# A change to a kernel

A Trainium2 kernel in raw Bass. Each change is traced through the code before it is run; then its result is given, and at the end why.

## The inputs

From the reference program:

~~~python
kernel_name = 'mk_decoder_preln_d1_seqx_r8_ec7f9f'
~~~

The reference program's inputs, by name, type and shape:

~~~text
x: float32 [32, 64, 256]
ctx_1024: float32 [32, 64, 128]
L0_attn_wq: float32 [256, 256]
L0_attn_wk: float32 [256, 256]
L0_attn_wv: float32 [256, 256]
L0_attn_wo: float32 [256, 256]
L0_attn_gq: float32 [256]
L0_attn_gk: float32 [256]
L0_attn_gv: float32 [256]
L0_attn_go: float32 [256]
L0_xattn_Wq: float32 [256, 2048]
L0_xattn_Wk: float32 [128, 2048]
L0_xattn_Wv: float32 [128, 2048]
L0_xattn_Wo: float32 [2048, 256]
L0_xattn_gq: float32 [128]
L0_xattn_gk: float32 [128]
L0_ffn_router_w: float32 [8, 256]
L0_ffn_gate_w: float32 [8, 688, 256]
L0_ffn_up_w: float32 [8, 688, 256]
L0_ffn_down_w: float32 [8, 256, 688]
~~~

## The kernel

This version passes the check below. Parts that the changes do not touch are left out, as marked.

~~~python
import concourse.bass as bass
from concourse import mybir
from contextlib import ExitStack
import math
F32 = mybir.dt.float32
F16 = mybir.dt.float16
BF16 = mybir.dt.bfloat16
I32 = mybir.dt.int32
U32 = mybir.dt.uint32
U16 = mybir.dt.uint16
ALU = mybir.AluOpType
ACT = mybir.ActivationFunctionType
AX = mybir.AxisListType
B, S, C = 32, 64, 256
# ... lines 15 to 27 left out
        self.engine, self.semaphore, self.count = engine, semaphore, 0
# ... lines 29 to 49 left out
PIECE = 512
NPIECE = NE * EC // PIECE
H2, D2, CC = 16, 128, 128
NG, GT = 4, 4
# ... lines 54 to 58 left out
SPLIT = H2 * D2 // 2
# ... lines 60 to 62 left out
def attention(nc, sem, dram, x_sb, cst, ao, hT, wq, wk, wvo, cT, ck):
# ... lines 64 to 66 left out
    with ctx:
# ... lines 68 to 95 left out
        sp = [sb(f"sp{i}", [P, H1, S], F32) for i in range(2)]
# ... lines 97 to 118 left out
        raw = [sb(f"a_raw{i}", [P, SPLIT], F32) for i in range(2)]
# ... lines 120 to 123 left out
        in_x = [sem(f"x_loaded{i}") for i in range(4)]
        raw_in = [sem(f"a_raw_in{i}") for i in range(2)]
        in_w, in_c, in_g, in_vo = sem("w_loaded"), sem("const_loaded"), sem("g_loaded"), sem("wv_wo_loaded")
        step, act_step = sem("a_dve_step"), sem("a_act_step")
        id_ready, pad_zero, stats_ready, norm_ready, floor_ready = (sem("a_" + n) for n in ("id_ready", "pad_zero", "stats_ready", "norm_ready", "floor_ready"))
        wabs_ready, wsum_ready, w_rounded, w_ready = (sem("a_" + n) for n in ("wabs_ready", "wsum_ready", "w_rounded", "w_ready"))
        u_done, sc_done, yq_done, z_done, kd_done, t_done, zT_done = (sem("a_" + n) for n in ("u_done", "sc_done", "yq_done", "z_done", "kd_done", "t_done", "zT_done"))
        q_done, k_done, v_done, qf_done, kf_done, vb_done = (sem("a_" + n) for n in ("q_done", "k_done", "v_done", "qf_done", "kf_done", "vb_done"))
        rows_done, s_done, mx_done, sub_done, exp_done, p_done, pT_done, o_done, rden_done, ao_done = (
            sem("a_" + n) for n in ("rows_done", "s_done", "mx_done", "sub_done", "exp_done", "p_done", "pT_done", "o_done", "rden_done", "ao_done"))
        ug_done, sq_done, rms_done, so_done, yo_done, zo_done, zt_done, zoT_done, wo_done = (
            sem("a_" + n) for n in ("ug_done", "sq_done", "rms_done", "so_done", "yo_done", "zo_done", "zt_done", "zoT_done", "wo_done"))
        x_done, st_done, rs_done, h_done, hh_done, hl_done, ht_done, hT_done = (
            sem("a_" + n) for n in ("x_done", "st_done", "rs_done", "h_done", "hh_done", "hl_done", "ht_done", "hT_done"))
        high_done, up_done, low_done, vo_done, vo_high, vo_low = (sem("a_" + n) for n in ("high_done", "up_done", "low_done", "vo_done", "vo_high", "vo_low"))
        half = SPLIT
        splits = [(dram["wq2"][k * P:(k + 1) * P, i * half:(i + 1) * half], wq[:, 0, k, i * half:(i + 1) * half], wq[:, 1, k, i * half:(i + 1) * half], W_UP, 1) for k in range(NCH) for i in range(2)]
        splits += [(dram["wk2"][:, i * half:(i + 1) * half], wk[:, 0, i * half:(i + 1) * half], wk[:, 1, i * half:(i + 1) * half], W_UP, 1) for i in range(2)]
        splits += [(dram["ctxT"][:, i * half:(i + 1) * half], cT[:, 2 * i:2 * i + 2, 0], cT[:, 2 * i:2 * i + 2, 1], CTX_UP, 2) for i in range(2)]
        splits += [(dram["ctx"][:, i * half:(i + 1) * half], ck[:, 0, 4 * i:4 * i + 4, :], ck[:, 1, 4 * i:4 * i + 4, :], CTX_UP, 4) for i in range(2)]
# ... lines 144 to 146 left out
        def pair(t, lag):
            j, rest = divmod(t - lag, 2)
            return j if rest == 0 and 0 <= j < NPAIRS else None
# ... lines 150 to 153 left out
        with nc.Block() as block:
            @block.sync
            def _(sp_):
                xv = dram["x"].rearrange("(t a) s c -> (a s) t c", a=2)
                for i in range(4):
                    sp_.dma_start(x_sb[:, 4 * i:4 * i + 4, :], xv[:, 4 * i:4 * i + 4, :]).then_inc(in_x[i], 16)
                    if i == 0:
                        sp_.dma_start(cst[:, :], dram["consts"]).then_inc(in_c, 16)
                for n in range(NSPLIT):
                    need(sp_, low_done, n - 1)
                    sp_.dma_start(raw[n % 2][:, :], splits[n][0]).then_inc(raw_in[n % 2], 16)
                    if n == 1:
                        sp_.dma_start(wvT_raw[:, :, :], dram["wvT"].rearrange("d (h c) -> d h c", c=CC)).then_inc(in_vo, 16)
                        sp_.dma_start(wo2_raw[:, :, :], dram["wo2"].rearrange("(h d) o -> d h o", d=D2)).then_inc(in_vo, 16)
            @block.gpsimd
            def _(pool):
# ... lines 170 to 182 left out
                def split_low(n):
                    pool.wait_ge(up_done, n + 1)
                    parts = splits[n][4]
                    nc.gpsimd.tensor_tensor(splits[n][2], raw[n % 2][:, :].rearrange("p (a n) -> p a n", a=parts) if parts > 1 else raw[n % 2][:, :], splits[n][1], ALU.subtract).then_inc(low_done, 1)
                for t in steps:
                    if pair(t, 2) is not None:
                        gained(pair(t, 2))
                    if pair(t, 7) is not None:
# ... lines 191 to 196 left out
            def _(act):
                for j, n in enumerate("qkvo"):
                    act.dma_start(w_raw[:, j * NCH:(j + 1) * NCH, :], dram["w" + n].rearrange("(k p) o -> p k o", p=P)).then_inc(in_w, 16)
                for j, n in enumerate("qkvo"):
                    act.dma_start(gains[:, j, :], dram["g" + n].partition_broadcast(P)).then_inc(in_g, 16)
# ... lines 202 to 223 left out
                def turned(i):
                    act.wait_ge(t_done, i + 1)
                    need(act, k_done, i - 1)
# ... lines 227 to 238 left out
                def exponent(i):
                    act.wait_ge(sub_done, i + 1)
                    nc.scalar.activation(sp[i % 2][:, :, :], sp[i % 2][:, :, :], ACT.Exp, scale=deq[:, i, 0:1]).then_inc(exp_done, 1)
# ... lines 242 to 245 left out
                def squares(j):
                    act.wait_ge(ao_done, 2 * j + 2)
                    for a in range(2):
                        need(act, sq_done, 2 * j + a)
                        nc.scalar.activation(junk[:, :], ao2[j % 2][:, a, :], ACT.Square, accum_out=ssq[:, j, a:a + 1]).then_inc(sq_done, 1)
                    act.wait_ge(sq_done, 2 * j + 2)
# ... lines 252 to 270 left out
                def split_high(n):
                    act.wait_ge(raw_in[n % 2], (n // 2 + 1) * 16)
                    src, high, low, up, parts = splits[n]
                    part = raw[n % 2][:, :].rearrange("p (a n) -> p a n", a=parts) if parts > 1 else raw[n % 2][:, :]
# ... lines 275 to 279 left out
                for t in steps:
                    if pair(t, 2) is not None:
                        squares(pair(t, 2))
                    if pair(t, 4) is not None:
# ... lines 284 to 286 left out
                    if pair(t, 2) is not None:
# ... lines 288 to 300 left out
                    if pair(t, 3) is not None:
# ... lines 302 to 304 left out
                    if pair(t, 6) is not None:
# ... lines 306 to 308 left out
            def _(dve):
# ... lines 310 to 358 left out
                def keys(i):
                    dve.wait_ge(k_done, i + 1)
# ... lines 361 to 363 left out
                def shifted(i):
# ... lines 365 to 369 left out
                    nc.vector.tensor_tensor(sp[i % 2][:, :, :], scores, mx[i % 2][:, :].unsqueeze(2).to_broadcast([P, H1, S]), ALU.subtract).then_inc(sub_done, 1)
                def outputs(i):
# ... lines 372 to 376 left out
                    need(dve, sq_done, 2 * (j - 1))
# ... lines 378 to 421 left out
                for t in steps:
                    if tile(t + 4):
                        front(t + 4)
                    if pair(t, 5) is not None:
                        residual(pair(t, 5))
                    if pair(t, 8) is not None:
                        turned_hidden(pair(t, 8))
                    if pair(t, 2) is not None:
# ... lines 430 to 434 left out
                    if pair(t, 3) is not None:
                        out_scale(pair(t, 3))
                    if pair(t, 6) is not None:
# ... lines 438 to 442 left out
                    if pair(t, 3) is not None:
                        out_integers(pair(t, 3))
                    if pair(t, 6) is not None:
                        hidden(pair(t, 6))
            @block.tensor
            def _(pe):
# ... lines 449 to 453 left out
                def turn_probs(i, part):
                    pe.wait_ge(exp_done, i + 1)
                    need(pe, pT_done, 2 * i + part)
                    for n in range(8):
                        for b in range(2):
                            rows = slice(S * b, S * b + S)
                            last = nc.tensor.matmul(pt[rows, n * S:(n + 1) * S], sp[i % 2][rows, 8 * part + n, :], cst[rows, IDENT + S * b:IDENT + S * b + S], start=True, stop=True)
# ... lines 461 to 477 left out
                def project(i):
                    pe.wait_ge(zT_done, 2 * i + 2)
                    for j, (bank, free, done) in enumerate(((qb, qf_done, q_done), (kb, kf_done, k_done))):
# ... lines 481 to 531 left out
                    need(pe, x_done, 2 * passed(t - 1, 5))
                    for a in range(2):
                        for l in range(2):
                            for k in range(NCH):
                                n = (a * 2 + l) * NCH + k
                                last = nc.tensor.transpose(g2[:, :].bitcast(F16)[:, n * P:(n + 1) * P], hp[:, a, l, k * P:(k + 1) * P], identh[:, :])
                    last.then_inc(ht_done, 1)
                def value_weights(t, n):
                    pe.wait_ge(in_vo, 32)
                    need(pe, ao_done, tiles(t))
                    need(pe, vo_low, n)
                    for i in range(2):
                        last = nc.tensor.matmul(g1[:, i * C:(i + 1) * C], wvT_raw[:, 2 * n + i, :], wo2_raw[:, 2 * n + i, :], start=True, stop=True)
                    last.then_inc(vo_done, 1)
                for t in steps:
                    if tile(t):
                        turn_probs(t, 0)
                    if pair(t, 8) is not None:
                        turn_hidden(t, pair(t, 8))
                    if pair(t, 2) is not None:
                        value_weights(t, pair(t, 2))
                    if pair(t, 4) is not None:
                        turn_out(t, pair(t, 4))
                    if pair(t, 5) is not None:
                        project_out(t, pair(t, 5))
                    if tile(t + 1):
                        scores(t + 1)
                    if tile(t):
                        turn_probs(t, 1)
                    if tile(t + 2):
                        project(t + 2)
                        values(t, t + 2)
                    if tile(t + 3):
                        turn(t, t + 3)
                    if tile(t):
                        outputs(t, t)
SCORE_SCALE = D2 ** 0.5 / (H_UP * W_UP * W_UP)
NU = H2 // 2
NPAIR = NG * NU
NHEAD = NG * H2
AHEAD = NU + 1
RW = GT * S
HB = H2 // 2
TAIL = NPAIR - NU
TERMS = ((0, 0), (0, 1), (1, 0))
def cross_attention(nc, sem, over, dram, x_sb, cst, ao, hT, wq, wk, wvo, cT, ck):
    ctx = ExitStack()
    sb = lambda n, s, d: ctx.enter_context(nc.sbuf_tensor(n, s, d))
    pb = lambda n, s, d: ctx.enter_context(nc.psum_tensor(n, s, d))
    with ctx:
        q_hl = sb("q_hl", [P, 2, 2 * AHEAD, GN], F16)
        k_hl = sb("k_hl", [P, 2, 2 * AHEAD, GN], F16)
        rec_k = ao[:, :, :]
        rec_q = sb("rec_q", [P, GT, 32], F32)
        logs = sb("x_logs", [P, 2, P], F32)
        kc = sb("x_kc", [P, P], F32)
        gains = sb("x_gains", [P, 5], F32)
        sqq = [sb(f"sqq{i}", [P, GN], F32) for i in range(2)]
        sqk = [sb(f"sqk{i}", [P, GN], F32) for i in range(2)]
        sc = [sb(f"x_sc{i}", [P, 2 * GT, S], F32) for i in range(2)]
        pf = sb("x_pf", [P, 2 * GT, S], F32)
        mx = [sb(f"x_mx{i}", [P, 2 * GT], F32) for i in range(2)]
        den = [sb(f"x_den{i}", [P, 2 * GT], F32) for i in range(2)]
        rden = [sb(f"x_rden{i}", [P, 2 * GT], F32) for i in range(2)]
        p_hl = [sb(f"x_p{i}", [P, 2, GN], F16) for i in range(2)]
        pT = sb("x_pT", [P, 2, 2, 2, P], F16)
        o_hl = [sb(f"x_o{i}", [P, 2, GN], F16) for i in range(2)]
        identh = sb("x_identh", [P, P], F16)
        qk = pb("xbank_qk", [P, 2, 512], F32)
        bank_q, bank_k = qk[:, 0], qk[:, 1]
        bank_s, bank_n = (pb(f"xbank_{n}", [P, 512], F32) for n in ("s", "n"))
        ob = pb("xbank_o", [P, 2, 512], F32)
        acc = [pb(f"xbank_a{i}", [P, 512], F32) for i in range(2)]
        g_in, g_ready = sem("x_gains_in"), sem("x_gain_ready")
        q_done, k_done, sq_done, ss_done, hq_done, lq_done, hk_done, lk_done = (sem("x_" + n) for n in ("q_done", "k_done", "sq_done", "ss_done", "hq_done", "lq_done", "hk_done", "lk_done"))
        log_done, kc_done, kc_saved, turned, rq_done, rqk_done = (sem("x_" + n) for n in ("log_done", "kc_done", "kc_saved", "turned", "rq_done", "rqk_done"))
        rk_in = [sem(f"x_rk_in{u}") for u in range(NU)]
        s_done, s_read, mx_done, sub_done, exp_done, sum_done, den_done, rden_done = (sem("x_" + n) for n in ("s_done", "s_read", "mx_done", "sub_done", "exp_done", "sum_done", "den_done", "rden_done"))
        pf_done, ph_done, pl_done, t_done, pT_done = (sem("x_" + n) for n in ("pf_done", "ph_done", "pl_done", "t_done", "pT_done"))
        o_done, oh_done, ol_done, acc_done, x_done = (sem("x_" + n) for n in ("o_done", "oh_done", "ol_done", "acc_done", "x_done"))
# ... lines 612 to 618 stand in the diff
        early = 2 * (-first_step)
        def piece(i):
            return 0 <= i < NPIECE
        def piece_at(N, r):
# ... lines 623 to 629 stand in the diff
                return late[:, (2 + r) * PIECE:(3 + r) * PIECE].bitcast(F16).rearrange("p (l n) -> p l n", l=2)
            return pair_own[:, :, :] if r else cT[:, 0]
        def pair(n):
            return 0 <= n < NPAIR
        def head(h):
            return 0 <= h < NHEAD
        def slot(h):
            return h % (2 * AHEAD)
        def batch(N):
            b, rest = divmod(N + AHEAD - HB // 2, HB // 2)
            return b if rest == 0 and 0 <= b < NHEAD // HB else None
        def ob_of(h):
            return qk if h >= 2 * TAIL - 1 and h % 2 else ob
        def bank_of(n):
            return bank_s if n <= TAIL else bank_n
        def query_bank(h):
            return acc[0][:, :] if h < H2 and h % 2 else bank_q
        def key_bank(h):
            return acc[1][:, :] if h < H2 and h % 2 else bank_k
        def banks_free(h):
            return h if h > H2 else h - 1
        nc.clear_and_free_semaphores(over)
        with nc.Block() as block:
            @block.sync
            def _(sp):
                sp.dma_start(gains[:, 0:1], dram["gq2"].rearrange("(p a) -> p a", a=1)).then_inc(g_in, 16)
                sp.dma_start(gains[:, 1:2], dram["gk2"].rearrange("(p a) -> p a", a=1)).then_inc(g_in, 16)
                def piece_load(i):
# ... lines 658 to 669 stand in the diff
                    for t in range(GT):
                        sp.dma_start(dram["key_norms"][g % 2].rearrange("b h t s -> t h b s")[t, first:first + HB],
                                     kc[32 * t + first:32 * t + first + HB, :].rearrange("h (b s) -> h b s", b=2)).then_inc(kc_saved, 16)
                def key_norms_in(b, part):
                    g, first = b * HB // H2, b * HB % H2
                    sp.wait_ge(kc_saved, (b + 1) * GT * 16)
                    if g:
                        sp.wait_ge(s_read, (b * HB - H2 + HB) // 2)
                    if b == 1:
                        for r in range(2):
                            sp.wait_ge(pair_out[r], early // 2 * 16)
                    for u in range(first // 2 + 2 * part, first // 2 + 2 * part + 2):
# ... lines 682 to 689 stand in the diff
                            piece_save(piece_at(N, r))
                    if batch(N) is not None:
                        key_norms_out(batch(N))
                    for part in range(2):
                        if batch(N - 1 - part) is not None:
                            key_norms_in(batch(N - 1 - part), part)
                for r in range(2):
                    sp.wait_ge(pair_out[r], (NPIECE + 1 - r) // 2 * 16)
            @block.gpsimd
            def _(pool):
                def both_norms(n):
                    g, u = n // NU, n % NU
                    pool.wait_ge(rq_done, 2 * n // HB + 1)
                    pool.wait_ge(rk_in[u], (g + 1) * 32)
                    rk = rec_k[:, 2 * u:2 * u + 2, :].rearrange("p h (t s) -> p h t s", s=S)
                    rq = rec_q[:, :, 2 * u:2 * u + 2].rearrange("p t h -> p h t").unsqueeze(3).to_broadcast([P, 2, GT, S])
                    nc.gpsimd.tensor_tensor(rk, rk, rq, ALU.mult).then_inc(rqk_done, 1)
                def quotient(n):
                    pool.wait_ge(rden_done, n + 1)
                    if n:
                        pool.wait_ge(ph_done, n)
                        pool.wait_ge(pl_done, n)
                    nc.gpsimd.tensor_tensor(pf[:, :, :], sc[n % 2][:, :, :], rden[n % 2][:, :].unsqueeze(2).to_broadcast([P, 2 * GT, S]), ALU.mult).then_inc(pf_done, 1)
                def quotient_low(n):
                    pool.wait_ge(ph_done, n + 1)
                    pool.wait_ge(pf_done, n + 1)
                    nc.gpsimd.tensor_tensor(p_hl[n % 2][:, 1, :], pf[:, :, :].rearrange("p a s -> p (a s)"), p_hl[n % 2][:, 0, :], ALU.subtract).then_inc(pl_done, 1)
                def piece_low(i):
                    pool.wait_ge(high_done, i + 1)
                    nc.gpsimd.tensor_scalar(raw(i), raw(i), W_UP, None, ALU.mult).then_inc(up_done, 1)
                    pool.wait_ge(up_done, i // 2 + 1)
                    nc.gpsimd.tensor_tensor(halves(i)[:, 1, :], raw(i), halves(i)[:, 0, :], ALU.subtract).then_inc(low_odd, 1)
                for N in steps:
                    n = N + 1
                    if piece(piece_at(N, 1)):
                        piece_low(piece_at(N, 1))
                    if N < TAIL:
                        if pair(n):
                            quotient(n)
                        if pair(n + 1):
                            both_norms(n + 1)
                        if pair(n):
                            quotient_low(n)
                    if N == TAIL - 1:
                        both_norms(n + 2)
                        quotient(n + 1)
                        quotient_low(n + 1)
                    if N >= TAIL and pair(n + 1):
                        if pair(n + 2):
                            both_norms(n + 2)
                        quotient(n + 1)
                        quotient_low(n + 1)
            @block.scalar
            def _(act):
                def query(h):
                    act.wait_ge(q_done, h + 1)
                    if h >= 2:
                        act.wait_ge(ss_done, h - 1)
                    nc.scalar.activation(sqq[h % 2][:, :], query_bank(h), ACT.Square, scale=1.0 / (H_UP * W_UP)).then_inc(sq_done, 1)
                    nc.scalar.copy(q_hl[:, 0, slot(h), :], query_bank(h)).then_inc(hq_done, 1)
                def key(h):
                    act.wait_ge(k_done, h + 1)
                    if h >= 2:
                        act.wait_ge(ss_done, h - 1)
                    nc.scalar.activation(sqk[h % 2][:, :], key_bank(h), ACT.Square, scale=1.0 / (CTX_UP * W_UP)).then_inc(sq_done, 1)
                def out_high(h):
                    act.wait_ge(o_done, h + 1)
                    nc.scalar.mul(o_hl[h % 2][:, 0, :].rearrange("p (b n) -> p b n", b=2), ob_of(h)[:, :, 0:RW], 1.0 / P_UP).then_inc(oh_done, 1)
                def norm_logs(b):
                    act.wait_ge(ss_done, (b + 1) * HB)
                    nc.scalar.activation(logs[:, :, :], bank_n[:, 0:2 * P].rearrange("p (a n) -> p a n", a=2), ACT.Ln, bias=gains[:, 3:4]).then_inc(log_done, 1)
                    act.wait_ge(log_done, b + 1)
                    if b:
                        act.wait_ge(kc_saved, b * GT * 16)
                    nc.scalar.activation(kc[:, :], logs[:, 1, :], ACT.Exp, scale=-0.5).then_inc(kc_done, 1)
                def query_norms(b):
                    g, first = b * HB // H2, b * HB % H2
                    act.wait_ge(turned, b + 1)
                    if g:
                        act.wait_ge(rqk_done, (b * HB - H2 + HB) // 2)
                    nc.scalar.activation(rec_q[:, :, first:first + HB], bank_n[:, 2 * P:3 * P].rearrange("p (t h) -> p t h", t=GT)[:, :, first:first + HB],
                                         ACT.Exp, scale=-0.5, bias=gains[:, 4:5]).then_inc(rq_done, 1)
                def turned_copy(n):
                    act.wait_ge(t_done, n + 1)
                    nc.scalar.copy(pT[:, :, :, :, :].rearrange("p e l a n -> p (e l a n)"), bank_s[:, :].bitcast(F16)).then_inc(pT_done, 1)
                def exponent(n):
                    act.wait_ge(sub_done, n + 1)
                    nc.scalar.activation(sc[n % 2][:, :, :], sc[n % 2][:, :, :], ACT.Exp).then_inc(exp_done, 1)
                def quotient_high(n):
                    act.wait_ge(pf_done, n + 1)
# ... lines 780 to 786 stand in the diff
                nc.scalar.preload_act_table_set("natural_log_exp_and_others")
                act.wait_ge(g_ready, 4)
                for N in steps:
                    n, m = N + 1, N + AHEAD
                    if piece(piece_at(N, 0)):
                        piece_high(piece_at(N, 0))
                    if head(2 * N - 1):
                        out_high(2 * N - 1)
                    if piece(piece_at(N, 1)):
                        piece_high(piece_at(N, 1))
                    if N >= TAIL:
                        if pair(N):
                            turned_copy(N)
                        if pair(n):
                            quotient_high(n)
                        if pair(N):
                            out_high(2 * N)
                        if pair(n + 1):
                            exponent(n + 1)
                        continue
                    if batch(N) is not None:
                        norm_logs(batch(N))
                    if pair(m):
                        query(2 * m)
                    if batch(N) is not None:
                        query_norms(batch(N))
                    if pair(N):
                        turned_copy(N)
                    if pair(n):
                        exponent(n)
                    if pair(m):
                        key(2 * m)
                    if pair(N):
                        out_high(2 * N)
                    if pair(m):
                        query(2 * m + 1)
                    if pair(n):
                        quotient_high(n)
                    if pair(m):
                        key(2 * m + 1)
                    if N == TAIL - 1:
                        exponent(n + 1)
            @block.vector
            def _(dve):
                dve.wait_ge(g_in, 32)
                nc.vector.scalar_tensor_tensor(out=gains[:, 2:3], in0=gains[:, 0:1], scalar=1.0 / CTX_UP, in1=gains[:, 1:2], op0=ALU.mult, op1=ALU.mult).then_inc(g_ready, 1)
                nc.vector.tensor_copy(identh[:, :], cst[:, IDENT:IDENT + P]).then_inc(g_ready, 1)
                nc.vector.memset(gains[:, 3:4], D2 * LN_EPS).then_inc(g_ready, 1)
                nc.vector.memset(gains[:, 4:5], math.log(SCORE_SCALE)).then_inc(g_ready, 1)
                dve.wait_ge(g_ready, 4)
                def query_low(h):
# ... lines 838 to 844 stand in the diff
                def out_low(h):
                    dve.wait_ge(oh_done, h + 1)
                    nc.vector.scalar_tensor_tensor(out=o_hl[h % 2][:, 1, :].rearrange("p (b n) -> p b n", b=2), in0=ob_of(h)[:, :, 0:RW], scalar=1.0 / P_UP,
                                                   in1=o_hl[h % 2][:, 0, :].rearrange("p (b n) -> p b n", b=2), op0=ALU.mult, op1=ALU.subtract).then_inc(ol_done, 1)
                def shifted(n):
                    r = n % 2
                    dve.wait_ge(s_done, n + 1)
                    dve.wait_ge(rqk_done, n + 1)
                    if n >= 2:
                        dve.wait_ge(pf_done, n - 1)
                    u = n % NU
                    nc.vector.tensor_tensor(sc[r][:, :, :].rearrange("p a s -> p (a s)"), bank_of(n)[:, :], rec_k[:, 2 * u:2 * u + 2, :].rearrange("p h c -> p (h c)"), ALU.mult).then_inc(s_read, 1)
                    dve.wait_ge(s_read, n + 1)
                    nc.vector.tensor_reduce(mx[r][:, :], sc[r][:, :, :], AX.X, ALU.max).then_inc(mx_done, 1)
                    dve.wait_ge(mx_done, n + 1)
                    nc.vector.tensor_tensor(sc[r][:, :, :], sc[r][:, :, :], mx[r][:, :].unsqueeze(2).to_broadcast([P, 2 * GT, S]), ALU.subtract).then_inc(sub_done, 1)
                def sums(n):
                    r = n % 2
                    dve.wait_ge(exp_done, n + 1)
                    nc.vector.tensor_reduce(den[r][:, :], sc[r][:, :, :], AX.X, ALU.add).then_inc(sum_done, 1)
                    dve.wait_ge(sum_done, n + 1)
                    nc.vector.reciprocal(den[r][:, :], den[r][:, :]).then_inc(den_done, 1)
                    dve.wait_ge(den_done, n + 1)
                    nc.vector.tensor_scalar(rden[r][:, :], den[r][:, :], P_UP, None, ALU.mult).then_inc(rden_done, 1)
                def residual(g):
                    dve.wait_ge(acc_done, g + 1)
                    for a in range(2):
                        xs = x_sb[:, g * GT + 2 * a:g * GT + 2 * a + 2, :].rearrange("p a c -> p (a c)")
                        nc.vector.scalar_tensor_tensor(out=xs, in0=acc[a][:, :], scalar=1.0 / (CTX_UP * W_UP), in1=xs, op0=ALU.mult, op1=ALU.add).then_inc(x_done, 1)
                def piece_low(i):
                    dve.wait_ge(high_done, i + 1)
                    nc.vector.scalar_tensor_tensor(out=halves(i)[:, 1, :], in0=raw(i), scalar=W_UP, in1=halves(i)[:, 0, :], op0=ALU.mult, op1=ALU.subtract).then_inc(low_even, 1)
                for N in steps:
                    n, m = N + 1, N + AHEAD
                    if head(2 * N - 1):
                        out_low(2 * N - 1)
                    if N >= TAIL:
                        if pair(n + 1):
                            shifted(n + 1)
                        if piece(piece_at(N, 0)):
                            piece_low(piece_at(N, 0))
                        if pair(N):
                            out_low(2 * N)
                        if pair(n + 1):
                            sums(n + 1)
                        if N % NU == 0:
                            residual(N // NU - 1)
                        continue
                    if pair(n):
                        shifted(n)
                    if piece(piece_at(N, 0)):
# ... lines 896 to 907 stand in the diff
                        query_low(2 * m + 1)
                    if pair(m):
                        key_halves(2 * m + 1)
                    if N == TAIL - 1:
                        shifted(n + 1)
                        sums(n + 1)
            @block.tensor
            def _(pe):
                def query(h):
                    if banks_free(h) > 0:
                        pe.wait_ge(lq_done, banks_free(h))
                    f, g = h % H2 * D2, h // H2
                    terms = [(k, a, b) for k in range(NCH) for a, b in TERMS]
                    for j, (k, a, b) in enumerate(terms):
                        last = nc.tensor.matmul(query_bank(h), wq[:, a, k, f:f + D2], hT[:, g, b * NCH + k, :], start=(j == 0), stop=(j == len(terms) - 1))
                    last.then_inc(q_done, 1)
                def key(h):
                    if banks_free(h) > 0:
                        pe.wait_ge(lk_done, banks_free(h))
                    f, g = h % H2 * D2, h // H2
                    for j, (a, b) in enumerate(TERMS):
                        last = nc.tensor.matmul(key_bank(h), wk[:, a, f:f + D2], cT[:, g, b, :], start=(j == 0), stop=(j == 2))
                    last.then_inc(k_done, 1)
                def squares(h):
                    e = h % H2
                    pe.wait_ge(sq_done, h * 2 + 2)
                    if h and h % HB == 0:
                        pe.wait_ge(rq_done, h // HB)
                    pick = cst[:, PICKH + 31 - e:PICKH + 63 - e]
                    for i, sq in enumerate((sqq[h % 2], sqk[h % 2])):
                        for t in range(GT):
                            last = nc.tensor.matmul(bank_n[32 * t:32 * t + 32, i * P:(i + 1) * P], pick, sq[:, t * P:(t + 1) * P],
                                                    start=(h % HB == 0 and i == 0), stop=(h % HB == HB - 1), skip_group_check=True)
                    last.then_inc(ss_done, 1)
                def turn_norms(b):
                    pe.wait_ge(log_done, b + 1)
                    nc.tensor.transpose(bank_n[:, 2 * P:3 * P], logs[:, 0, :], cst[:, IDENT:IDENT + P]).then_inc(turned, 1)
                def scores(n):
                    pe.wait_ge(lq_done, n * 2 + 2)
                    pe.wait_ge(lk_done, n * 2 + 2)
                    if n == 1:
                        pe.wait_ge(s_read, 1)
                    if 1 < n <= TAIL:
                        pe.wait_ge(pT_done, n - 1)
                    if n == TAIL + 1:
                        pe.wait_ge(rq_done, NHEAD // HB)
                    if n > TAIL + 1:
                        pe.wait_ge(s_read, n)
                    bank = bank_of(n)
                    for e in range(2):
                        h = slot(2 * n + e)
                        for t in range(GT):
                            for j, (a, c) in enumerate(TERMS):
                                for b in range(2):
                                    at = slice(t * P + b * S, t * P + b * S + S)
                                    last = nc.tensor.matmul(bank[b * S:b * S + S, e * RW + t * S:e * RW + t * S + S], q_hl[:, a, h, at], k_hl[:, c, h, at], start=(j == 0), stop=(j == 2))
                    last.then_inc(s_done, 1)
                def turn_p(n):
                    pe.wait_ge(pl_done, n + 1)
                    if n < TAIL:
                        pe.wait_ge(s_read, n + 2)
                    else:
                        pe.wait_ge(pT_done, n)
                    for e in range(2):
                        for l in range(2):
                            for a in range(2):
                                at = (e * 2 + l) * 2 + a
                                last = nc.tensor.transpose(bank_s[:, :].bitcast(F16)[:, at * P:(at + 1) * P], p_hl[n % 2][:, l, e * RW + a * P:e * RW + (a + 1) * P], identh[:, :])
                    last.then_inc(t_done, 1)
                def attend(h):
                    pe.wait_ge(pT_done, h // 2 + 1)
                    if h == 2 * TAIL - 1:
                        pe.wait_ge(lq_done, NHEAD)
                        pe.wait_ge(lk_done, NHEAD)
                    elif h > 2 * TAIL:
                        pe.wait_ge(ol_done, h - 1)
                    elif h:
                        pe.wait_ge(ol_done, h)
                    bank = ob_of(h)
                    for a in range(2):
# ... lines 988 to 1008 left out
                for N in steps:
# ... lines 1010 to 1026 left out
                    if batch(N) is not None:
                        turn_norms(batch(N))
                    if pair(m):
                        key(2 * m)
# ... lines 1031 to 1036 left out
                    if pair(m):
                        query(2 * m + 1)
                        if m < NU:
                            key(2 * m + 1)
                        squares(2 * m)
                        if m >= NU:
                            key(2 * m + 1)
# ... lines 1044 to 1063 left out
def experts(nc, sem, dram, x_sb, cst, ao, arena, out):
# ... lines 1065 to 1069 left out
    with ctx:
# ... lines 1071 to 1126 left out
        s = {n: sem("f_" + n) for n in names}
        rows_arrived = [sem(f"f_rows_in{i}") for i in range(2)]
        w_in = [sem(f"f_w_in{i}") for i in range(2)]
        to_ready = sem("f_to_ready")
        y_saved = [sem(f"f_y_saved{i}") for i in range(2)]
# ... lines 1132 to 1144 left out
        with nc.Block() as block:
            @block.sync
            def _(sp):
                sp.dma_start(dram["token_out"][0:NT * P, :].rearrange("(t p) c -> p t c", p=P), x_sb[:, :, :]).then_inc(s["x_saved"], 16)
                sp.dma_start(wr[:, :, :], dram["wr"].rearrange("p (k e) -> p k e", k=NCH)).then_inc(s["wr_in"], 16)
                for e in range(NE):
                    if e == 3:
                        sp.wait_ge(s["h_saved"], 32)
                        sp.wait_ge(s["routed"], 1)
                    sp.dma_start(wgu[:, e, :].rearrange("p (l n) -> p l n", l=2), dram["w_hl"][:, :, e * EC:e * EC + GUC].rearrange("l p n -> p l n")).then_inc(w_in[e % 2], 16)
                    at = e * EC + GUC
                    tail = (FT - 1) * C
                    sp.dma_start(wd[:, e, 0:tail], dram["w_hl"][0, :, at:at + tail]).then_inc(w_in[e % 2], 16)
                    sp.dma_start(wd[:, e, DC:2 * DC], dram["w_hl"][1, :, at:at + DC]).then_inc(w_in[e % 2], 16)
                    for l in range(2):
                        sp.dma_start(wd[l * S:l * S + S, e, tail:DC], dram["w_hl"][l, 0:S, at + tail:at + DC]).then_inc(w_in[e % 2], 16)
                    if e:
                        sp.wait_ge(w_in[(e - 1) % 2], ((e - 1) // 2 + 1) * 80)
                        sp.sem_inc(s["experts_in"], 1)
                sp.wait_ge(w_in[(NE - 1) % 2], NE // 2 * 80)
                sp.sem_inc(s["experts_in"], 1)
                for r in range(2):
                    sp.wait_ge(y_saved[r], 16 * ((NSLOT + 1 - r) // 2))
                for c in range(NCHUNK):
                    part = slice(c * NT * P // NCHUNK, (c + 1) * NT * P // NCHUNK)
                    sp.dma_start(out.rearrange("b s c -> (b s) c")[part, :], dram["token_out"][part, :]).then_inc(s["out_saved"], 16)
                sp.wait_ge(s["out_saved"], 16 * NCHUNK)
            @block.gpsimd
            def _(pool):
# ... lines 1174 to 1177 left out
                def slot(n, r):
                    if slot_there(n, 1):
# ... lines 1180 to 1184 left out
                        nc.gpsimd.indirect_dma_start(out=rows_in[r ^ 1][:, :], out_offset=None, in_=dram["h_rows"],
                                                     in_offset=bass.IndirectOffsetOnAxis(ap=at[r ^ 1][:, 0:1], axis=0)).then_inc(rows_arrived[r ^ 1], 16)
                    if slot_there(n, -3):
# ... lines 1188 to 1195 left out
                        nc.gpsimd.indirect_dma_start(out=dram["token_out"], out_offset=bass.IndirectOffsetOnAxis(ap=to[:, 0:1], axis=0),
# ... lines 1197 to 1199 left out
            def _(act):
# ... lines 1201 to 1206 left out
                for u in range(2):
                    act.wait_ge(s["hl_ready"], u * 4 + 4)
                    act.dma_start(dram["h_rows"].rearrange("(t p) c -> p t c", p=P)[:, u * 8:u * 8 + 8, :], hp[:, u * 8:u * 8 + 8, :]).then_inc(s["h_saved"], 16)
# ... lines 1210 to 1452 left out
def decoder(nc, dram, out):
    ctx = ExitStack()
    with ctx:
        sem = lambda n: ctx.enter_context(nc.semaphore(n))
# ... lines 1457 to 1469 left out
        with nc.sbuf_tensor("wk", [P, 2, H2 * D2], F16) as wk, nc.sbuf_tensor("cT", [P, NG, 2, GN], F16) as cT, nc.sbuf_tensor("ck", [P, 2, NT // 2, 2 * CC], F16) as ck:
            attention(nc, attention_sem, dram, x_sb, cst, ao, hT, wq, wk, wvo, cT, ck)
            cross_attention(nc, sem, attention_sems, dram, x_sb, cst, ao, hT, wq, wk, wvo, cT, ck)
        experts(nc, sem, dram, x_sb, cst, ao, arena, out)
_OUTS = [((32, 64, 256), "float32")]
def kernel(**inputs):
# ... lines 1476 to 1497 left out
    lay["wx"] = np.ascontiguousarray(np.concatenate([gu, down], axis=2).reshape(P, NE * EC))
    lay["wr"] = np.ascontiguousarray(a["L0_ffn_router_w"].T.reshape(NCH, P, NE).transpose(1, 0, 2).reshape(P, NCH * NE))
    nc = _bacc.Bacc("TRN2", target_bir_lowering=False, num_devices=1)
    arrays, dram = {}, {}
    for name, v in lay.items():
        arrays[f"in_{name}"] = v
        dram[name] = nc.dram_tensor(f"in_{name}", v.shape, _mybir.dt.from_np(v.dtype), kind="ExternalInput").ap()
    out = nc.dram_tensor("out_0_dram", _OUTS[0][0], _mybir.dt.from_np(np.dtype(_OUTS[0][1])), kind="ExternalOutput").ap()
    for name, shape, kind in (("w_hl", (2, P, NE * EC), np.float16), ("h_rows", (NT * P, 2 * C), np.float16), ("key_norms", (2, 2, H2, GT, S), np.float32), ("token_out", ((NT + 1) * P, C), np.float32)):
        dram[name] = nc.dram_tensor(name, shape, _mybir.dt.from_np(np.dtype(kind)), kind="Internal").ap()
    decoder(nc, dram, out)
    r = _run(nc, [arrays], core_ids=[0])
    return r.results[0]["out_0_dram"]
~~~

## The check

Each version is built for the chip and then run in the instruction-level simulator with its race detector on. The run must end, and the outputs must be finite and agree with the reference within bounds. A version can fail by a data race, a semaphore race, a deadlock, NaN or inf, wrong values, a read of memory that it has not written, or a refusal by the build. The simulator fills memory that was never written with NaN and refuses most reads of bytes that still belong to an earlier tile.

## Change 1, to the kernel above

~~~diff
--- before.py
+++ after.py
@@ -612,7 +612,7 @@
         late = rec_k[:, H2 // 2:, :].rearrange("p h c -> p (h c)")
         parked = hT[:, 0].rearrange("p j n -> p (j n)").bitcast(F32)
         pair_own = sb("x_pair", [P, 2, PIECE], F16)
-        raw_in, pair_out = [sem(f"x_raw_in{i}") for i in range(2)], [sem(f"x_pair_out{i}") for i in range(2)]
+        raw_in, pair_out = [sem(f"x_raw_in{i}") for i in range(4)], [sem(f"x_pair_out{i}") for i in range(2)]
         high_done, up_done, low_even, low_odd = sem("x_pair_high"), sem("x_piece_up"), sem("x_low_even"), sem("x_low_odd")
         steps = range(-AHEAD, NPAIR + 1)
         first_step = 1 - AHEAD
@@ -623,7 +623,13 @@
             return 2 * (N - first_step) + r
         def raw(i):
             r = i % 2
+            if i < early - 4 and i % 4 >= 2:
+                return (pf if r else sc[0])[:, :, :].rearrange("p a s -> p (a s)")
             return (late if i < early else parked)[:, r * PIECE:(r + 1) * PIECE]
+        def loaded_behind(i):
+            if i < early - 6:
+                return i + 4
+            return i + 2 if i >= early - 4 and piece(i + 2) else None
         def halves(i):
             r = i % 2
             if i < early:
@@ -658,12 +664,12 @@
                     if i == early:
                         sp.wait_ge(q_done, H2)
                         sp.wait_ge(k_done, H2)
-                    sp.dma_start(raw(i), dram["wx"][:, i * PIECE:(i + 1) * PIECE]).then_inc(raw_in[i % 2], 16)
+                    sp.dma_start(raw(i), dram["wx"][:, i * PIECE:(i + 1) * PIECE]).then_inc(raw_in[i % 4], 16)
                 def piece_save(i):
                     sp.wait_ge(low_odd if i % 2 else low_even, i // 2 + 1)
                     sp.dma_start(dram["w_hl"][:, :, i * PIECE:(i + 1) * PIECE].rearrange("l p n -> p l n"), halves(i)).then_inc(pair_out[i % 2], 16)
-                    if piece(i + 2):
-                        piece_load(i + 2)
+                    if loaded_behind(i) is not None:
+                        piece_load(loaded_behind(i))
                 def key_norms_out(b):
                     g, first = b * HB // H2, b * HB % H2
                     sp.wait_ge(kc_done, b + 1)
@@ -682,8 +688,8 @@
                         for w in range(2):
                             sp.dma_start(rec_k[w * S:w * S + S, 2 * u:2 * u + 2, :].rearrange("p h c -> p (h c)"),
                                          dram["key_norms"][g % 2, w, 2 * u:2 * u + 2].rearrange("h t s -> (h t s)").partition_broadcast(S)).then_inc(rk_in[u], 16)
-                piece_load(0)
-                piece_load(1)
+                for i in range(4):
+                    piece_load(i)
                 for N in steps:
                     for r in range(2):
                         if piece(piece_at(N, r)):
@@ -780,7 +786,7 @@
                     nc.scalar.copy(p_hl[n % 2][:, 0, :], pf[:, :, :].rearrange("p a s -> p (a s)")).then_inc(ph_done, 1)
                 def piece_high(i):
                     r = i % 2
-                    act.wait_ge(raw_in[r], (i // 2 + 1) * 16)
+                    act.wait_ge(raw_in[i % 4], (i // 4 + 1) * 16)
                     if i >= 2:
                         act.wait_ge(pair_out[r], i // 2 * 16)
                     nc.scalar.mul(halves(i)[:, 0, :], raw(i), W_UP).then_inc(high_done, 1)
@@ -838,7 +844,7 @@
                     dve.wait_ge(hq_done, h + 1)
                     nc.vector.tensor_tensor(q_hl[:, 1, slot(h), :], query_bank(h), q_hl[:, 0, slot(h), :], ALU.subtract).then_inc(lq_done, 1)
                 def key_halves(h):
-                    dve.wait_ge(sq_done, h * 2 + 2)
+                    dve.wait_ge(k_done, h + 1)
                     nc.vector.tensor_scalar(k_hl[:, 0, slot(h), :], key_bank(h), gains[:, 2:3], None, ALU.mult).then_inc(hk_done, 1)
                     dve.wait_ge(hk_done, h + 1)
                     nc.vector.scalar_tensor_tensor(out=k_hl[:, 1, slot(h), :], in0=key_bank(h), scalar=gains[:, 2:3], in1=k_hl[:, 0, slot(h), :], op0=ALU.mult, op1=ALU.subtract).then_inc(lk_done, 1)
@@ -896,12 +902,11 @@
                         piece_low(piece_at(N, 0))
                     if pair(m):
                         query_low(2 * m)
+                        key_halves(2 * m)
                     if pair(n):
                         sums(n)
                     if N > 0 and N % NU == 0:
                         residual(N // NU - 1)
-                    if pair(m):
-                        key_halves(2 * m)
                     if pair(N):
                         out_low(2 * N)
                     if pair(m):
~~~

### Trace

1. The diff, hunk by hunk.
   - `raw_in` grows from 2 to 4 semaphores.
   - `raw(i)` puts some early pieces in `sc[0]` and `pf`. The new `loaded_behind(i)` names the load that follows each save.
   - `piece_load` increments `raw_in[i % 4]`.
   - `piece_save` calls `piece_load(loaded_behind(i))`.
   - The initial loads are 0 to 3.
   - `piece_high` waits `raw_in[i % 4]` for `(i // 4 + 1) * 16`.
   - `key_halves` waits `k_done >= h + 1`, where it waited `sq_done >= 2h + 2`.
   - `key_halves(2 * m)` moves ahead of `sums(n)` on the Vector queue.

2. Constants. NPAIR = 32, AHEAD = 9, TAIL = 24, `first_step` = -8 and `early` = 16. `piece_at(N, r)` is 2(N + 8) + r. Pieces 2, 3, 6, 7, 10 and 11 use `sc[0]` (even) or `pf` (odd). Pieces 0, 1, 4, 5, 8, 9 and 12 to 15 use `late`; later ones use `parked`. `sc[0]` and `pf` are [P, 8, 64] fp32, which is 512 elements and equals PIECE, so the shapes fit.

3. Is each piece loaded once? The start loads 0 to 3. Saves 0 to 9 load 4 to 13, saves 10 and 11 load nothing, and save 12 loads 14, save 13 loads 15, save 14 loads 16, and so on. There is no gap and no repeat.

4. Is a raw buffer overwritten early? Load 4 follows save 0, which waits `low_even >= 1`. That low half waited `high_done`, so both readers of `late[0]` are finished. Load 12 follows save 8 (same buffer), and load 14 follows save 12. Load 6 into `sc[0]` follows save 2, and load 7 into `pf` follows save 3. Every reuse is closed by `sp.wait_ge(low_odd if i % 2 else low_even, i // 2 + 1)`.

5. Counts on `raw_in`. Index 2 gets pieces 2, 6, 10, 14; piece 14 waits (3 + 1) * 16 = 64, which is four loads. Load 14 is issued after save 12, long after piece 10 was consumed. Load 16 on index 0 follows save 14, after piece 12 was consumed. Two loads of one index are therefore never in flight together, and the shared-semaphore hazard of partial DMA increments does not arise.

6. Do `sc[0]` and `pf` return to the softmax in time? Pieces 10 and 11 run at N = -3. `shifted(0)` first writes `sc[0]` at N = -1 on Vector; `piece_low(10)` there waited for the ACT reader through `high_done`, and its own read is covered through `s_done`, since Tensor's `query(14)`, ahead of `scores(0)`, waits `lq_done >= 13`, posted after `piece_low(10)`. `quotient(0)` writes `pf` at N = -1 on GpSimd, after the waits on `up_done` in `piece_low(13)` and `piece_low(15)` there, which cover the earlier `piece_low(11)`. No DMA into either buffer remains, since saves 10 and 11 load nothing. This closes.

7. `key_norms_in(1)` overwrites the `late` half of `ao` from N = 0. It waits `pair_out[r] >= 8 * 16`, so pieces 0 to 15 are saved, raw reads included. `late` holds 8 * 256 = 2048 elements: two raw pieces, with halves behind them.

8. Can the earlier `key_halves(2m)` deadlock? It needs `k_done >= 2m + 1`. On Tensor, `turn_p(N)` may need `s_read >= N + 2`, supplied by `shifted(N + 1)`, which still precedes it on Vector. `pl_done >= N + 1` depends on `sums(N)` from the previous step. Lines 1010 to 1026 are left out, but no printed wait needs this step's `sums(n)` before `key(2m)`.

9. Is a `k_hl` slot reused early? Head 2m shares a slot with head 2m - 18, pair N. `shifted(N)` waited `s_done >= N + 1` a step before, so `scores(N)` has finished reading.

10. The removed wait was `dve.wait_ge(sq_done, h * 2 + 2)`. It did two jobs: it made `lk_done` imply that the ACT Square had left `key_bank(h)`, and it kept ACT and Vector apart in that bank.

11. First job: can Tensor overwrite the bank under ACT's Square? For m >= 8, `key(2m + 1)` stands behind `squares(2m)`, which waits `sq_done >= 4m + 2`. For m < 8 the odd head uses `acc[1]`, whose previous user is head 2m - 1. Before `key(2m)`, `turn_norms(b)` at batch steps needs `ss_done` for all heads up to 2m - 1, so `squares(2m - 1)` must lie ahead of it on Tensor. At other steps its place is in left-out lines. Probably ordered, though not printed for every step.

12. Second job: what now separates the two readers? ACT runs `act.wait_ge(k_done, h + 1)` and then `nc.scalar.activation(sqk[h % 2][:, :], key_bank(h), ACT.Square, ...)`. Vector now runs `dve.wait_ge(k_done, h + 1)` and then `nc.vector.tensor_scalar(k_hl[:, 0, slot(h), :], key_bank(h), ...)`. Take h = 0 at N = -9: `bank_k`, all 128 partitions, 512 fp32 columns. Both are released by the same increment of `k_done`. Vector had waited `hq_done >= 1`, which comes from ACT's query copy, an instruction before ACT's key Square, so it orders nothing here.

13. Does a later wait separate them? The second Vector read waits only `hk_done`. ACT's `key` waits `k_done` and, for h >= 2, `ss_done >= h - 1`, which concerns head h - 2. Neither engine waits for the other on head h. A middle head, h = 33, has the same picture in `bank_k`, and so has h = 63.

14. Is read against read harmless? The bytes are not changed, so values would agree under a plain byte-hazard view. The Trainium skill's PSUM page, though, states that any two engines in one bank and quadrant at once raise a collision, ScalarE read with VectorE read included, and that colliding readers mostly get wrong data. Other printed pairs of this kind are serialised: `query_low` waits `hq_done` and `out_low` waits `oh_done`.

15. Weighing. The piece pipeline closes at every count, and no space grows. The fault is the ACT Square and the Vector `tensor_scalar` reading `key_bank(h)` unordered from head 0 on, a PSUM bank conflict. A second, weaker risk is the Tensor overwrite of step 11, of the same class. The doubt is whether the check counts two reads of a bank. The forecast is a reported bank conflict.

Verdict before the run: it fails with a data race (chance of passing: 42 in 100).

### Result

The version failed with a data race.

~~~text
PsumBankConflict: PSUM bank conflict (core 0): DVE READ(xbank_qk) and the earlier Activation READ(xbank_qk) both use PSUM bank 1, partitions 0-31, and nothing orders them: the earlier instruction is Activation instruction #297 and engine DVE is only synchronized with Activation instructions through #296.
Prior Instruction I-4905 : ACT Activation wait:S[x_k_done]>=1 out=[dt.float32@sqk0_set:[[512, 128], [1, 512]]] in=[dt.float32@xbank_qk_set+512:[[1024, 128], [1, 512]], 0, 0.0009765625, 0] func=ActivationFunctionType.Square  update:S[x_sq_done]++1
Current Instruction I-5936 : DVE TensorScalarPtr wait:S[x_k_done]>=1 out=[dt.float16@k_hl_set:[[18432, 128], [1, 512]]] in=[dt.float32@xbank_qk_set+512:[[1024, 128], [1, 512]], dt.float32@x_gains_set+2:[[5, 128], [1, 1]]] op0=AluOpType.mult reverse0=False op1=AluOpType.bypass reverse1=False apply_transpose=False is_tensor_scalar_addr=False is_scalar_tensor_tensor=False is_tensor_tensor_scan=False negate_second_output=False  update:S[x_hk_done]++1
~~~

## Trying a fix

Step 12 found it: the Activation `Square` I-4905 and the DVE read I-5936 both wait only `x_k_done` >= 1 and share PSUM bank 1 of `xbank_qk`. In `key_halves`, `sq_done >= 2h + 2` must hold before the Vector read, since Activation's key Square supplies that count.

~~~diff
--- before.py
+++ after.py
@@ -845,5 +845,5 @@
                     nc.vector.tensor_tensor(q_hl[:, 1, slot(h), :], query_bank(h), q_hl[:, 0, slot(h), :], ALU.subtract).then_inc(lq_done, 1)
                 def key_halves(h):
-                    dve.wait_ge(k_done, h + 1)
+                    dve.wait_ge(sq_done, h * 2 + 2)
                     nc.vector.tensor_scalar(k_hl[:, 0, slot(h), :], key_bank(h), gains[:, 2:3], None, ALU.mult).then_inc(hk_done, 1)
                     dve.wait_ge(hk_done, h + 1)
~~~

Count 2h + 2 of `sq_done` comes only after the key Square of head h, so both Vector reads follow it, and `lk_done` again covers it for Tensor. The new risk is a deadlock, because `key_halves(2 * m)` stays before `sums(n)`. Activation's `key(2 * m)` needs `exponent(n)`, fed by the earlier `shifted(n)`, and older quotients, not this step's sums. The raw buffers have not run to the end yet, but their counts close. Chance of passing: 88 in 100.

The patched version passed the check.

The run confirms that the restored wait removes the conflict and that the kernel, piece pipeline included, ends with right values; it was not run on a chip. The patch cures the fault. It gives up the overlap of `key_halves` with the key `Square` of the same head. The early `key_halves(2 * m)` and the extra loads stay, though no run tested either alone.

## Why change 1 failed

The rule comes from the message and from the Trainium skill's PSUM page: two engines must not use one bank and quadrant at once, two reads included. Before the change, `dve.wait_ge(sq_done, h * 2 + 2)` kept Vector behind ScalarE, which posts two squares per head. By that page a chip would be harmed too wherever the two reads meet in time: a collision error, and mostly wrong data for the colliding readers. No run on a chip is shown.

The trace in hindsight. Steps 12 and 13 decided it, and they hold. Step 14 supplied the rule, and the result settles the doubt of step 15: the check does count two reads of a bank.

Step 11 rested partly on left-out Tensor lines. No run reported its suspected overwrite of `key_bank(h)` under the `Square`. The patched version does not have it, since `lk_done` again follows `sq_done`. Step 8 also leaned on left-out lines; the patched version keeps `key_halves(2 * m)` ahead of `sums(n)` and ends, so that order alone makes no deadlock there.

To carry over. When a wait on another reader's completion is replaced by a wait on the common producer, check whether both readers sit in one PSUM bank and quadrant: two engines that only read still need an order between them.
